# A change to a kernel

A Trainium2 kernel in raw Bass. Each change is traced through the code before it is run; then its result is given, and at the end why.

## The inputs

From the reference program:

~~~python
kernel_name = 'mk_xattn_seq_d1_seqx_r8_1d617c'
~~~

The reference program's inputs, by name, type and shape:

~~~text
x: float32 [64, 64, 256]
ctx_2048: float32 [64, 64, 256]
L0_xattn_ln1_w: float32 [256]
L0_xattn_ln1_b: float32 [256]
L0_xattn_ln2_w: float32 [256]
L0_xattn_ln2_b: float32 [256]
L0_xattn_maa_x: float32 [256]
L0_xattn_maa_w1: float32 [256, 160]
L0_xattn_maa_w2: float32 [5, 32, 256]
L0_xattn_maa_stack: float32 [5, 256]
L0_xattn_time_decay: float32 [256]
L0_xattn_decay_w1: float32 [256, 64]
L0_xattn_decay_w2: float32 [64, 256]
L0_xattn_faaaa: float32 [32, 8]
L0_xattn_Wr: float32 [256, 256]
L0_xattn_Wk: float32 [256, 256]
L0_xattn_Wv: float32 [256, 256]
L0_xattn_Wg: float32 [256, 256]
L0_xattn_Wo: float32 [256, 256]
L0_xattn_gn_w: float32 [256]
L0_xattn_gn_b: float32 [256]
L0_xattn_ffn_maa_k: float32 [256]
L0_xattn_ffn_maa_r: float32 [256]
L0_xattn_ffn_Wk: float32 [256, 256]
L0_xattn_ffn_Wr: float32 [256, 256]
L0_xattn_ffn_Wv: float32 [256, 256]
~~~

## The kernel

This version passes the check below. Parts that the changes do not touch are left out, as marked.

~~~python
from contextlib import ExitStack
import concourse.bass as bass
from concourse import mybir
F32 = mybir.dt.float32
ALU = mybir.AluOpType
ACT = mybir.ActivationFunctionType
B, L, E, H = 64, 64, 256, 32
S = E // H
LORA, DECAY = 32, 64
EPS = 1e-5
ROOT = 16
assert ROOT * ROOT == E
P = 128
FOLD, DFOLD = P // LORA, P // DECAY
HF = E // P
SEQS = [4, 6, 8, 8, 8, 8, 8, 8, 6]
FIRST = [sum(SEQS[:c]) for c in range(len(SEQS))]
NCH = len(SEQS)
NB = 8
T = NB * L
TT = T // P
assert sum(SEQS) == B and all(2 <= n <= NB and n * L % P == 0 for n in SEQS)
G4 = P // H
JH = S // G4
NQ = JH * HF
DVE_ORDER = [("a3", 3), ("mix4", 2), ("sc2", 3), ("sc3", 3), ("rs2", 3), ("rs3", 3), ("rk", 2), ("out", 4),
             ("att", 3), ("a0", 2), ("bonus", 2), ("cen", 3), ("shift", 1), ("sc0", 2), ("a1", 2), ("gate", 3),
             ("rs0", 2), ("mix0", 1), ("res", 3), ("mix1", 1), ("sc1", 2), ("mix2", 1), ("rs1", 2), ("a2", 2),
             ("mix3", 1), ("shift2", 3)]
PE_ORDER = [("P4", 2), ("W1", 1), ("X01", 1), ("WO", 3), ("S0", 2), ("X2", 1), ("P0", 1), ("X3", 1), ("S1", 2),
            ("T2", 3), ("P1", 1), ("X4", 1), ("RR", 3), ("D1", 1), ("KK", 3), ("D2", 1), ("P3", 1), ("Y2", 3),
            ("S2", 2), ("S3", 2), ("CB", 1), ("T1", 0), ("M", 2), ("VR", 2)]
ACT_ORDER = [("w", 2), ("r", 2), ("nrm", 1), ("xn", 1), ("sq", 3), ("rstd", 3), ("tg", 2), ("th", 1),
             ("st", 0), ("st2", 3), ("v", 1), ("nrm2", 3), ("xn2", 3), ("k", 1), ("rr", 3), ("thd", 1),
             ("kk", 3)]
POOL_ORDER = [("rd2", 4), ("s03", 3), ("ad3", 2), ("ad4", 2), ("rd1", 1), ("ad0", 1), ("s00", 2), ("ay", 4),
              ("s01", 2), ("s02", 2), ("ad1", 1)]
SP_ORDER = [("lx", 2), ("vst", 3), ("sx2", 5), ("vl0", 3), ("vl1", 3), ("lr", 4)]
LAGS = 5
ADDED = (0, 1, 3, 4)
MIXED = {0: 1, 1: 2, 3: 4, 4: 5}
FILL = 2
BY_DMA = (1, 3, 4)
VECS = ["ln1_w", "ln1_b", "ln2_w", "ln2_b", "maa_x", "maa0", "maa1", "maa2", "maa3", "maa4",
        "time_decay", "u", "gn_w", "gn_b", "ffn_k", "ffn_r"]
COL = {name: HF * n for n, name in enumerate(VECS)}
MIX_K, MIX_W, MIX_V, MIX_R, MIX_G = range(5)
MIXES = [MIX_V, MIX_K, MIX_W, MIX_R, MIX_G]
LARGE = ["Wv", "Wk", "Wr", "Wg", "Wo", "Fr", "Fk", "Fv"]
def extent(c):
    return SEQS[c], SEQS[c] * L, SEQS[c] * L // P
def build(nc, x, prev, s0, vecs, w1, w2, dw1, dw2, large, consts, out):
    vscr = nc.dram_tensor("v_scratch", [2, E * T], F32, kind="Internal").ap()
    with ExitStack() as ctx:
        def sb(name, shape):
            return ctx.enter_context(nc.sbuf_tensor(name, shape, F32))
        def sem(name):
            return ctx.enter_context(nc.semaphore(name))
        prev_sb = sb("prev_sb", [P, 2, HF, B])
        s0_sb = sb("s0_sb", [P, HF, S, B])
        vec_sb = sb("vec_sb", [P, HF * len(VECS)])
        w1_sb = sb("w1_sb", [P, HF, 5 * LORA])
        w2_sb, w24_sb = sb("w2_sb", [P, E]), sb("w24_sb", [P, FOLD, E])
        dw1_sb = sb("dw1_sb", [P, HF, DECAY])
        dw2_sb = sb("dw2_sb", [P, DFOLD, E])
        large_sb = sb("large_sb", [P, len(LARGE), HF, E])
        const_sb = sb("const_sb", [P, 2 * P + HF * P + HF * H])
        eps_sb = sb("eps_sb", [P, 1])
        eps_row = sb("eps_row", [P, 1])
        neg_half = sb("neg_half", [P, TT])
        ident = const_sb[:, 0:P]
        head_mean = const_sb[:, P:2 * P]
        sum_u_wide = const_sb[:, 2 * P:2 * P + HF * P].rearrange("p (a m) -> p a m", a=HF)
        sum_k = const_sb[:, 2 * P + HF * P:].rearrange("p (a m) -> p a m", a=HF)
        x_tok = sb("x_tok", [P, 2, TT, E])
        mean1 = sb("mean1", [P, TT])
        var1 = sb("var1", [P, TT])
        rs1 = sb("rs1", [P, TT])
        sh1 = sb("sh1", [P, TT])
        xhat = sb("xhat", [P, TT, E])
        xn = sb("xn", [P, 2, HF, T])
        sx = sb("sx", [P, HF, T])
        mix = sb("mix", [P, HF, T])
        th = sb("th", [P, 2, T])
# ... lines 85 to 91 left out
        bonus = sb("bonus", [P, 2, JH, T])
        vrep = sb("vrep", [P, HF, S * T])
        kv = sb("kv", [P, 2, G4, NB, L])
        att = sb("att", [P, JH, T])
        sq = sb("sq", [P, JH, T])
        rstd = sb("rstd", [P, T])
        xres = sb("xres", [P, TT, E])
        mean2 = sb("mean2", [P, TT])
        var2 = sb("var2", [P, TT])
        rs2 = sb("rs2", [P, TT])
        sh2 = sb("sh2", [P, TT])
        xn2 = sb("xn2", [P, HF, T])
        xk = sb("xk", [P, HF, T])
        xr = sb("xr", [P, HF, T])
        trr = sb("trr", [P, TT, E])
        ob = sb("ob", [P, TT, E])
        pa = ctx.enter_context(nc.psum_tensor("pa", [P, 2, T], F32))
        pb = ctx.enter_context(nc.psum_tensor("pb", [P, 2, T], F32))
        pc = ctx.enter_context(nc.psum_tensor("pc", [P, 2, T], F32))
        patt = ctx.enter_context(nc.psum_tensor("patt", [P, JH, T], F32))
        pc_tok = pc[:, :, :].rearrange("p a (t e) -> p (a t) e", e=E)
        in_const, in_vec, in_prev, in_w1, in_w2, in_dw, in_s0 = [
            sem(n) for n in ("in_const", "in_vec", "in_prev", "in_w1", "in_w2", "in_dw", "in_s0")]
        in_vk, in_rg, in_late = [sem(n) for n in ("in_vk", "in_rg", "in_late")]
        LARGE_PARTS = [(["Wv", "Wk"], in_vk), (["Wr", "Wg"], in_rg), (["Wo", "Fv"], in_late)]
# ... lines 117 to 121 left out
        mixed, rk_ready, bonus_ready, sg_ready = [sem(n) for n in ("mixed", "rk_ready", "bonus_ready", "sg_ready")]
        x5_ready = {n: sem(f"x5_ready{n}") for n in ADDED}
        x5_added = {n: sem(f"x5_added{n}") for n in ADDED}
        kv_ready, state_ready, rs_ready = [sem(n) for n in ("kv_ready", "state_ready", "rs_ready")]
        att_ready, cen_ready, scaled, y_ready, x2_ready = [sem(n) for n in ("att_ready", "cen_ready", "scaled", "y_ready", "x2_ready")]
        mean2_ready, var2_ready, xhat2_ready, sx2_ready, xk_ready, xr_ready = [sem(n) for n in ("mean2_ready", "var2_ready", "xhat2_ready", "sx2_ready", "xk_ready", "xr_ready")]
        gated, out_ready, u_put, fv_put, ln_put = [sem(n) for n in ("gated", "out_ready", "u_put", "fv_put", "ln_put")]
        x2_stored, y_added, squared1, squared2 = [sem(n) for n in ("x2_stored", "y_added", "squared1", "squared2")]
        xn_ready, th_ready, v_ready, k_ready, thd_ready, r_ready = [sem(n) for n in ("xn_ready", "th_ready", "v_ready", "k_ready", "thd_ready", "r_ready")]
        e_ready, w_ready, sq_ready, ln_ready, rstd_ready = [sem(n) for n in ("e_ready", "w_ready", "sq_ready", "ln_ready", "rstd_ready")]
        xn2_ready, trr_ready, relu_ready, kk_ready = [sem(n) for n in ("xn2_ready", "trr_ready", "relu_ready", "kk_ready")]
        t1_done, w1_done, x_done, pv_done, pk_done, d1_done, pr_done, d2_done, pg_done, cb_done = [
            sem(n) for n in ("t1_done", "w1_done", "x_done", "pv_done", "pk_done", "d1_done", "pr_done", "d2_done", "pg_done", "cb_done")]
        summed, mean_done, var_done, wo_done, t2_done, rr_done, kk_done, y2_done = [
            sem(n) for n in ("summed", "mean_done", "var_done", "wo_done", "t2_done", "rr_done", "kk_done", "y2_done")]
        rk, kk_buf, xhat2, sx2, e_buf = th, sq, ob, sq, mix
        def vec(name, half):
            return vec_sb[:, COL[name] + half:COL[name] + half + 1]
        def weight(name, kt):
            return large_sb[:, LARGE.index(name), kt, :]
        def whole(name):
            return large_sb[:, LARGE.index(name)].rearrange("p a e -> p (a e)")
        def by_seq(ap):
            return ap.rearrange("p (b t) -> p b t", t=L)
        v_in_half = [v_in, sem("v_in1")]
        def x5_slot(n):
            return n % 4
        def dma_adds(c, n):
            return c >= FILL and n in BY_DMA
        def wait_x5(engine, c, n):
            if dma_adds(c, n):
                engine.wait_ge(x5_added[n], 16 * (c + 1 - FILL))
            else:
                engine.wait_ge(x5_ready[n], min(c + 1, FILL) if n in BY_DMA else c + 1)
        def tokens(dram, c):
            n = extent(c)[1]
            return dram[FIRST[c] * L:FIRST[c] * L + n, :].rearrange("(t p) e -> p t e", p=P)
# ... lines 159 to 161 left out
            def scratch(c, p):
                n = extent(c)[1]
                return vscr[p, 0:E * n].rearrange("(h d t) -> h d t", h=H, d=S)
            def load_x(c, p):
                if c >= 2:
                    sp.wait_ge(xhat_ready, c - 1)
                sp.dma_start(x_tok[:, p, 0:extent(c)[2]], tokens(x, c)).then_inc(x_in[p], 16)
            def load_large(names, done):
                lo, hi = LARGE.index(names[0]), LARGE.index(names[-1]) + 1
                sp.dma_start(large_sb[:, lo:hi, :, :], large[:, lo:hi]).then_inc(done, 16)
            def load_next(c, p):
                if c >= 2:
                    load_x(c, p)
            def store_v(c, p):
                sp.wait_ge(v_ready, c + 1)
                for j in range(JH):
                    sp.dma_start(scratch(c, p)[:, G4 * j:G4 * (j + 1), :].rearrange("h d t -> d h t"),
                                 v_sb[:, j, 0:extent(c)[1]]).then_inc(v_stored, 16)
# ... lines 180 to 189 left out
            def load_res(c, p):
                if c >= 1:
                    sp.wait_ge(x2_stored, 16 * c)
                    sp.wait_ge(xhat2_ready, c)
                sp.dma_start(xres[:, 0:extent(c)[2], :], tokens(x, c)).then_inc(res_in, 16)
# ... lines 195 to 228 left out
        def _(pool):
            pool.memset(w_sb[:, :, :, :, 0:1], 0.0).then_inc(inited, 1)
            pool.memset(eps_sb[:, :], EPS).then_inc(inited, 1)
            pool.memset(eps_row[:, :], E * EPS).then_inc(inited, 1)
            pool.memset(neg_half[:, :], -0.5).then_inc(inited, 1)
            pool.wait_ge(inited, 4)
            def add_xn(c, n):
                if not dma_adds(c, n):
                    return
                pool.wait_ge(mixed, 5 * c + MIXED[n])
                nt = extent(c)[1]
                pool.dma_start(x5[:, x5_slot(n), :, 0:nt], xn[:, c % 2, :, 0:nt], accum_op=ALU.add).then_inc(x5_added[n], 16)
            def token_scale(c, var, rs, done, var_ready, used):
                pool.wait_ge(var_ready, c + 1)
                if c >= 1:
                    pool.wait_ge(used, c)
                n = extent(c)[2]
                pool.tensor_tensor(rs[:, 0:n], var[:, 0:n], neg_half[:, 0:n], ALU.pow).then_inc(done, 1)
            def put_s0(c, q):
                j, half = divmod(q, HF)
                if c > 0 or q >= 2:
                    pool.wait_ge(summed, NQ * c + q - 1)
                if c == 0 and q == 0:
                    pool.wait_ge(in_s0, 16)
                nb = extent(c)[0]
                pool.tensor_copy(kv[:, q % 2, :, 0:nb, 0],
                                 s0_sb[:, half, G4 * j:G4 * (j + 1), FIRST[c]:FIRST[c] + nb]).then_inc(s0_put, 1)
            def add_y(c):
                if c == NCH - 1:
                    return
                pool.wait_ge(gated, c + 1)
                pool.wait_ge(x2_stored, 16 * (c + 1))
                pool.dma_start(tokens(out, c), trr[:, 0:extent(c)[2], :], accum_op=ALU.add).then_inc(y_added, 16)
            stages = {
                "ay": add_y, **{f"ad{n}": (lambda c, n=n: add_xn(c, n)) for n in ADDED},
                "rd1": lambda c: token_scale(c, var1, rs1, scale1_ready, var1_ready, xhat_ready),
                "rd2": lambda c: token_scale(c, var2, rs2, scale2_ready, var2_ready, xhat2_ready),
                **{f"s0{q}": (lambda c, q=q: put_s0(c, q)) for q in range(NQ)}}
            for i in range(NCH + LAGS):
                for name, lag in POOL_ORDER:
                    if 0 <= i - lag < NCH:
                        stages[name](i - lag)
        @block.vector
        def _(dve):
            def a_shift(c, p):
                dve.wait_ge(xn_ready, c + 1)
                nb, n = extent(c)[0:2]
                seqs = [ap[:, :, 0:n].rearrange("p a (b t) -> p a b t", t=L) for ap in (sx, xn[:, c % 2])]
                if c == 0:
                    dve.wait_ge(in_prev, 16)
                dve.tensor_tensor(seqs[0][:, :, :, 0], prev_sb[:, 1, :, FIRST[c]:FIRST[c] + nb], seqs[1][:, :, :, 0], ALU.subtract)
                dve.tensor_tensor(seqs[0][:, :, :, 1:L], seqs[1][:, :, :, 0:L - 1], seqs[1][:, :, :, 1:L], ALU.subtract).then_inc(sx_ready, 1)
                dve.wait_ge(sx_ready, c + 1)
                if c >= 1:
                    dve.wait_ge(w1_done, c)
                    dve.wait_ge(w_ready, c)
                for a in range(HF):
                    ins = dve.scalar_tensor_tensor(out=mix[:, a, 0:n], in0=sx[:, a, 0:n], scalar=vec("maa_x", a),
                                                   in1=xn[:, p, a, 0:n], op0=ALU.mult, op1=ALU.add)
                ins.then_inc(mix_ready, 1)
            def mix_half(c, n, a, src):
                g, nt = MIXES[n], extent(c)[1]
                return dve.scalar_tensor_tensor(out=x5[:, x5_slot(n), a, 0:nt], in0=src[:, 0:nt], scalar=vec(f"maa{g}", a),
                                                in1=sx[:, a, 0:nt], op0=ALU.add, op1=ALU.mult)
            def add_xn(c, n):
                nt = extent(c)[1]
                if not dma_adds(c, n):
                    dve.wait_ge(mixed, 5 * c + MIXED[n])
                    dst = x5[:, x5_slot(n), :, 0:nt]
                    dve.tensor_tensor(dst, dst, xn[:, c % 2, :, 0:nt], ALU.add).then_inc(x5_ready[n], 1)
            def a_mix(c, p, n):
                dve.wait_ge(x_done, 4 * c + (4 if n == 4 else 1))
# ... lines 301 to 318 left out
            def a_rk(c, p):
                dve.wait_ge(r_ready, c + 1)
                dve.wait_ge(k_ready, c + 1)
                dve.wait_ge(x_done, 4 * (c + 1))
                n = extent(c)[1]
                dve.tensor_tensor(rk[:, :, 0:n], r_sb[:, p, :, 0:n], k_sb[:, p, :, 0:n], ALU.mult).then_inc(rk_ready, 1)
            def a_bonus(c, p):
                dve.wait_ge(cb_done, c + 1)
                if c >= 2:
                    dve.wait_ge(att_ready, c - 1)
                n = extent(c)[1]
                dve.tensor_tensor(bonus[:, p, :, 0:n], v_sb[:, :, 0:n], pb[:, 0:1, 0:n].broadcast_to([P, JH, n]), ALU.mult).then_inc(bonus_ready, 1)
            def b_products(c, p, q):
                j, half = divmod(q, HF)
                dve.wait_ge(k_ready, c + 1)
                dve.wait_ge(v_in_half[half], 16 * (c + 1))
                if c > 0 or q >= 2:
                    dve.wait_ge(summed, NQ * c + q - 1)
                nb, n = extent(c)[0:2]
                kk = by_seq(k_sb[:, p, half, 0:n])[:, :, 0:L - 1].unsqueeze(1).broadcast_to([P, G4, nb, L - 1])
                vv = vrep[:, half, 0:S * n].rearrange("p (d b t) -> p d b t", d=S, t=L)
                dve.tensor_tensor(kv[:, q % 2, :, 0:nb, 1:L], vv[:, G4 * j:G4 * (j + 1), :, 0:L - 1], kk, ALU.mult).then_inc(kv_ready, 1)
            def b_scan(c, p, q):
                dve.wait_ge(kv_ready, NQ * c + q + 1)
                dve.wait_ge(s0_put, NQ * c + q + 1)
                dve.wait_ge(w_ready, c + 1)
                nb = extent(c)[0]
                for d in range(G4):
                    flat = kv[:, q % 2, d, 0:nb].rearrange("p b t -> p (b t)")
                    ins = dve.tensor_tensor_scan(flat, w_sb[:, p, q % HF, 0:nb].rearrange("p b t -> p (b t)"), flat, 0.0, ALU.mult, ALU.add)
                ins.then_inc(state_ready, 1)
            def b_read(c, p, q):
                dve.wait_ge(state_ready, NQ * c + q + 1)
                dve.wait_ge(r_ready, c + 1)
                nb, n = extent(c)[0:2]
                flat = kv[:, q % 2, :, 0:nb].rearrange("p d b t -> p d (b t)")
                dve.tensor_tensor(flat, flat, r_sb[:, p, q % HF:q % HF + 1, 0:n].broadcast_to([P, G4, n]), ALU.mult).then_inc(rs_ready, 1)
            def c_att(c, p):
                dve.wait_ge(summed, NQ * (c + 1))
                if c >= 1:
                    dve.wait_ge(wo_done, c)
                dve.wait_ge(bonus_ready, c + 1)
                n = extent(c)[1]
                dve.tensor_tensor(att[:, :, 0:n], patt[:, :, 0:n], bonus[:, p, :, 0:n], ALU.add).then_inc(att_ready, 1)
            def c_center(c, p):
                dve.wait_ge(mean_done, c + 1)
                n = extent(c)[1]
                dve.tensor_tensor(att[:, :, 0:n], att[:, :, 0:n], pc[:, 0:1, 0:n].broadcast_to([P, JH, n]), ALU.subtract).then_inc(cen_ready, 1)
            def c_gate(c, p):
                dve.wait_ge(rstd_ready, c + 1)
                n = extent(c)[1]
                for j in range(JH):
                    ins = dve.scalar_tensor_tensor(out=att[:, j, 0:n], in0=att[:, j, 0:n], scalar=vec("gn_w", j),
                                                   in1=rstd[:, 0:n], op0=ALU.mult, op1=ALU.mult)
                ins.then_inc(scaled, 1)
                dve.wait_ge(scaled, c + 1)
                dve.wait_ge(sg_ready, c + 1)
                for j in range(JH):
                    ins = dve.scalar_tensor_tensor(out=att[:, j, 0:n], in0=att[:, j, 0:n], scalar=vec("gn_b", j),
                                                   in1=sg[:, p, j, 0:n], op0=ALU.add, op1=ALU.mult)
                ins.then_inc(y_ready, 1)
            def c_res(c, p):
                dve.wait_ge(wo_done, c + 1)
                dve.wait_ge(res_in, 16 * (c + 1))
                n = extent(c)[2]
                dve.tensor_tensor(xres[:, 0:n, :], xres[:, 0:n, :], pc_tok[:, 0:n], ALU.add).then_inc(x2_ready, 1)
            def c_shift(c, p):
                dve.wait_ge(xn2_ready, c + 1)
                nb, n = extent(c)[0:2]
                seqs = [ap[:, :, 0:n].rearrange("p a (b t) -> p a b t", t=L) for ap in (sx2, xn2)]
                dve.tensor_tensor(seqs[0][:, :, :, 0], prev_sb[:, 0, :, FIRST[c]:FIRST[c] + nb], seqs[1][:, :, :, 0], ALU.subtract)
                dve.tensor_tensor(seqs[0][:, :, :, 1:L], seqs[1][:, :, :, 0:L - 1], seqs[1][:, :, :, 1:L], ALU.subtract).then_inc(sx2_ready, 1)
                dve.wait_ge(sx2_ready, c + 1)
                for dst, name, done in ((xr, "ffn_r", xr_ready), (xk, "ffn_k", xk_ready)):
                    for a in range(HF):
                        ins = dve.scalar_tensor_tensor(out=dst[:, a, 0:n], in0=sx2[:, a, 0:n], scalar=vec(name, a),
                                                       in1=xn2[:, a, 0:n], op0=ALU.mult, op1=ALU.add)
                    ins.then_inc(done, 1)
            def c_out(c, p):
                dve.wait_ge(y2_done, c + 1)
                dve.wait_ge(trr_ready, c + 1)
                n = extent(c)[2]
                dve.scalar_tensor_tensor(out=trr[:, 0:n, :], in0=trr[:, 0:n, :], scalar=1.0, in1=pc_tok[:, 0:n],
                                         op0=ALU.add, op1=ALU.mult).then_inc(gated, 1)
                if c == NCH - 1:
                    dve.wait_ge(gated, c + 1)
                    dve.wait_ge(t2_done, c + 1)
                    dve.tensor_tensor(ob[:, 0:n, :], trr[:, 0:n, :], xres[:, 0:n, :], ALU.add).then_inc(out_ready, 1)
            dve.wait_ge(in_vec, 16)
            stages = {
# ... lines 409 to 411 left out
                **{f"a{q}": (lambda c, p, q=q: b_products(c, p, q)) for q in range(NQ)},
                **{f"sc{q}": (lambda c, p, q=q: b_scan(c, p, q)) for q in range(NQ)},
                **{f"rs{q}": (lambda c, p, q=q: b_read(c, p, q)) for q in range(NQ)},
                "att": c_att, "cen": c_center, "gate": c_gate, "res": c_res, "shift2": c_shift, "out": c_out}
            for i in range(NCH + LAGS):
                for name, lag in DVE_ORDER:
                    if 0 <= i - lag < NCH:
                        stages[name](i - lag, (i - lag) % 2)
        @block.scalar
        def _(act):
            def moments(c, src, mean, var, scratch, mean_ready, squared, var_ready, used):
                if c >= 1:
                    act.wait_ge(used, c)
# ... lines 425 to 433 left out
            def a_moments(c, p):
                act.wait_ge(x_in[p], 16 * (c // 2 + 1))
                if c >= 1:
                    act.wait_ge(t1_done, c)
                moments(c, x_tok[:, p], mean1, var1, xhat, mean1_ready, squared1, var1_ready, xhat_ready)
            def c_moments(c, p):
                act.wait_ge(x2_ready, c + 1)
                if c >= 1:
                    act.wait_ge(t2_done, c)
                moments(c, xres, mean2, var2, xhat2, mean2_ready, squared2, var2_ready, xhat2_ready)
# ... lines 444 to 453 left out
            def a_norm(c, p):
                normalize(c, x_tok[:, p], mean1, rs1, sh1, xhat, scale1_ready, shift1_ready, xhat_ready)
            def c_norm(c, p):
                normalize(c, xres, mean2, rs2, sh2, xhat2, scale2_ready, shift2_ready, xhat2_ready)
# ... lines 458 to 468 left out
            def put_u():
                act.wait_ge(in_const, 16)
                for a in range(HF):
                    ins = act.activation(sum_u_wide[:, a], sum_u_wide[:, a], ACT.Copy, scale=vec("u", a))
                ins.then_inc(u_put, 1)
# ... lines 474 to 489 left out
            def a_k(c, p):
                act.wait_ge(pk_done, c + 1)
                if c >= 2:
                    act.wait_ge(kv_ready, NQ * (c - 1))
                n = extent(c)[1]
                act.activation(k_sb[:, p, :, 0:n], pa[:, :, 0:n], ACT.Copy).then_inc(k_ready, 1)
            def a_thd(c, p):
                act.wait_ge(d1_done, c + 1)
                nf = extent(c)[1] // DFOLD
                act.activation(thd[:, 0:nf], pa[:, 0, 0:nf], ACT.Tanh).then_inc(thd_ready, 1)
# ... lines 500 to 505 left out
            def a_w(c, p):
# ... lines 507 to 514 left out
                if c >= 2:
                    act.wait_ge(state_ready, NQ * (c - 1))
                if c < 2:
                    act.wait_ge(inited, 4)
                act.activation(w_sb[:, p, :, 0:nb, 1:L],
                               e_buf[:, :, 0:n].rearrange("p a (b t) -> p a b t", t=L)[:, :, :, 0:L - 1],
                               ACT.Exp, scale=-1.0).then_inc(w_ready, 1)
            def a_gate(c, p):
                act.wait_ge(pg_done, c + 1)
                if c >= 2:
                    act.wait_ge(y_ready, c - 1)
                n = extent(c)[1]
                act.activation(sg[:, p, :, 0:n], pa[:, :, 0:n], ACT.Silu).then_inc(sg_ready, 1)
            def c_sq(c, p):
                act.wait_ge(cen_ready, c + 1)
                n = extent(c)[1]
                act.activation(sq[:, :, 0:n], att[:, :, 0:n], ACT.Square).then_inc(sq_ready, 1)
            def c_rstd(c, p):
                act.wait_ge(var_done, c + 1)
                if c >= 1:
                    act.wait_ge(scaled, c)
                n = extent(c)[1]
                act.activation(rstd[:, 0:n], pc[:, 1, 0:n], ACT.Ln, bias=eps_sb[:, 0:1]).then_inc(ln_ready, 1)
                act.wait_ge(ln_ready, c + 1)
                act.activation(rstd[:, 0:n], rstd[:, 0:n], ACT.Exp, scale=-0.5).then_inc(rstd_ready, 1)
            def c_xn(c, p):
                act.wait_ge(t2_done, c + 1)
                if c >= 1:
                    act.wait_ge(xk_ready, c)
                n = extent(c)[1]
                for a in range(HF):
                    ins = act.activation(xn2[:, a, 0:n], pc[:, a, 0:n], ACT.Identity, bias=vec("ln2_b", a), scale=vec("ln2_w", a))
                ins.then_inc(xn2_ready, 1)
            def c_rr(c, p):
                act.wait_ge(rr_done, c + 1)
                if c == 0:
                    act.wait_ge(in_late, 16)
                    act.activation(whole("Fv"), whole("Fv"), ACT.Copy, scale=0.5).then_inc(fv_put, 1)
                else:
                    act.wait_ge(y_added, 16 * c)
                n = extent(c)[2]
                act.activation(trr[:, 0:n, :], pc_tok[:, 0:n], ACT.Tanh, scale=0.5).then_inc(trr_ready, 1)
            def c_kk(c, p):
                act.wait_ge(kk_done, c + 1)
                if c >= 1:
                    act.wait_ge(y2_done, c)
                n = extent(c)[1]
                act.activation(kk_buf[:, :, 0:n], pc[:, :, 0:n], ACT.Relu).then_inc(relu_ready, 1)
                act.wait_ge(relu_ready, c + 1)
                act.activation(kk_buf[:, :, 0:n], kk_buf[:, :, 0:n], ACT.Square).then_inc(kk_ready, 1)
            act.wait_ge(in_vec, 16)
            for name in ("ln1_w", "ln2_w"):
                both = vec_sb[:, COL[name]:COL[name] + HF]
                ins = act.activation(both, both, ACT.Copy, scale=float(ROOT))
            ins.then_inc(ln_put, 1)
            act.wait_ge(ln_put, 1)
            act.wait_ge(inited, 4)
            stages = {
                "st": a_moments, "st2": c_moments, "nrm": a_norm, "xn": a_xn, "th": a_tanh, "v": a_v, "k": a_k, "thd": a_thd, "r": a_r, "w": a_w, "tg": a_gate,
                "sq": c_sq, "rstd": c_rstd, "nrm2": c_norm, "xn2": c_xn, "rr": c_rr, "kk": c_kk}
# ... lines 575 to 579 left out
        def _(pe):
            def transposes(c, dst, src, done):
                for a in range(HF):
                    for t in range(extent(c)[2]):
                        ins = pe.transpose(dst[:, a, t * P:(t + 1) * P], src[:, t, a * P:(a + 1) * P], ident)
                ins.then_inc(done, 1)
# ... lines 586 to 591 left out
            def project_tok(c, w, src, done):
                for t in range(extent(c)[2]):
                    for a in range(HF):
                        ins = pe.matmul(pc_tok[:, t], src[:, a, t * P:(t + 1) * P], w(a), start=(a == 0), stop=(a == HF - 1))
                ins.then_inc(done, 1)
            def t1(c, p):
                pe.wait_ge(xhat_ready, c + 1)
                if c >= 1:
                    pe.wait_ge(r_ready, c)
                transposes(c, pa, xhat, t1_done)
# ... lines 602 to 616 left out
            def lora_half(c, n, a, dst):
                g, nt = MIXES[n], extent(c)[1]
                rows = slice(g * LORA, (g + 1) * LORA)
                return pe.matmul(dst[:, 0:nt], w2_sb[rows, a * P:(a + 1) * P], th[rows, 0, 0:nt], start=True, stop=True)
# ... lines 621 to 631 left out
            def x23(c, p, a):
                pe.wait_ge(mixed, 5 * c + 2 + a)
                lora_half(c, 2, a, pb[:, 0])
                lora_half(c, 3, a, pb[:, 1]).then_inc(x_done, 1)
# ... lines 636 to 643 left out
            def p_unit(c, p, n, name, freed, done):
                wait_x5(pe, c, n)
                if c == 0 and n in (0, 3):
                    pe.wait_ge(in_vk if n == 0 else in_rg, 16)
                if freed is not None:
                    pe.wait_ge(freed, c + 1)
                if n == 4 and c + 1 < NCH:
                    pe.wait_ge(xn_ready, c + 2)
                project(c, pa, lambda a: weight(name, a), x5[:, x5_slot(n)], done)
# ... lines 653 to 684 left out
                for a in range(HF):
                    ins = pe.matmul(pb[:, 0, 0:n], sum_u_wide[:, a, :], rk[:, a, 0:n], start=(a == 0), stop=(a == HF - 1))
                ins.then_inc(cb_done, 1)
            def sums(c, p, q):
                j, half = divmod(q, HF)
                pe.wait_ge(rs_ready, NQ * c + q + 1)
                if q == 0 and c >= 1:
                    pe.wait_ge(att_ready, c)
                nb, n = extent(c)[0:2]
                for d in range(G4):
                    ins = pe.matmul(patt[d * H:(d + 1) * H, j, 0:n], sum_k[:, half, :],
                                    kv[:, q % 2, d, 0:nb].rearrange("p b t -> p (b t)"), start=(half == 0), stop=(half == HF - 1))
                ins.then_inc(summed, 1)
            def mean(c, p):
                pe.wait_ge(att_ready, c + 1)
                if c >= 1:
                    pe.wait_ge(gated, c)
                n = extent(c)[1]
                for j in range(JH):
                    ins = pe.matmul(pc[:, 0, 0:n], head_mean, att[:, j, 0:n], start=(j == 0), stop=(j == JH - 1))
                ins.then_inc(mean_done, 1)
            def var(c, p):
                pe.wait_ge(sq_ready, c + 1)
                n = extent(c)[1]
                for j in range(JH):
                    ins = pe.matmul(pc[:, 1, 0:n], head_mean, sq[:, j, 0:n], start=(j == 0), stop=(j == JH - 1))
                ins.then_inc(var_done, 1)
            def wo(c, p):
                if c == 0:
                    pe.wait_ge(in_late, 16)
                pe.wait_ge(y_ready, c + 1)
                project_tok(c, lambda a: weight("Wo", a), att, wo_done)
            def t2(c, p):
                pe.wait_ge(xhat2_ready, c + 1)
                transposes(c, pc, xhat2, t2_done)
            def rr(c, p):
                pe.wait_ge(xr_ready, c + 1)
                project_tok(c, lambda a: weight("Fr", a), xr, rr_done)
            def kk(c, p):
                pe.wait_ge(xk_ready, c + 1)
                pe.wait_ge(trr_ready, c + 1)
                project(c, pc, lambda a: weight("Fk", a), xk, kk_done)
            def y2(c, p):
                pe.wait_ge(kk_ready, c + 1)
                if c == 0:
                    pe.wait_ge(fv_put, 1)
                project_tok(c, lambda a: weight("Fv", a), kk_buf, y2_done)
            pe.wait_ge(in_const, 16)
            stages = {
# ... lines 734 to 737 left out
                "P3": lambda c, p: p_unit(c, p, 3, "Wr", thd_ready, pr_done),
                "P4": lambda c, p: p_unit(c, p, 4, "Wg", r_ready, pg_done),
                **{f"S{q}": (lambda c, p, q=q: sums(c, p, q)) for q in range(NQ)},
                "M": mean, "VR": var, "WO": wo, "T2": t2, "RR": rr, "KK": kk, "Y2": y2}
            for i in range(NCH + LAGS):
                for name, lag in PE_ORDER:
                    if 0 <= i - lag < NCH:
                        stages[name](i - lag, (i - lag) % 2)
def kernel(x, ctx_2048, **w):
# ... lines 747 to 750 left out
    x, state = np.asarray(x), np.asarray(ctx_2048)
    def halves(a):
        return np.ascontiguousarray(a.reshape(HF, P, -1).transpose(1, 0, 2))
    def dh(a):
        return a.reshape(*a.shape[:-1], H, S).swapaxes(-1, -2).reshape(a.shape)
# ... lines 756 to 774 left out
    head_mean = (rows[:, None] % H == rows[None, :] % H) / np.float32(S)
# ... lines 776 to 782 left out
    for name in list(arrays):
        a = np.ascontiguousarray(arrays.pop(name))
        arrays["in_" + name] = a
        args.append(nc.dram_tensor("in_" + name, a.shape, F32, kind="ExternalInput").ap())
    args.append(nc.dram_tensor("out", (B * L, E), F32, kind="ExternalOutput").ap())
# ... lines 788 to 791 left out
~~~

## The check

Each version is built for the chip and then run in the instruction-level simulator with its race detector on. The run must end, and the outputs must be finite and agree with the reference within bounds. A version can fail by a data race, a semaphore race, a deadlock, NaN or inf, wrong values, a read of memory that it has not written, or a refusal by the build. The simulator fills memory that was never written with NaN and refuses most reads of bytes that still belong to an earlier tile.

## Change 1, to the kernel above

~~~diff
--- before.py
+++ after.py
@@ -24,12 +24,12 @@
 JH = S // G4
 NQ = JH * HF
 DVE_ORDER = [("a3", 3), ("mix4", 2), ("sc2", 3), ("sc3", 3), ("rs2", 3), ("rs3", 3), ("rk", 2), ("out", 4),
-             ("att", 3), ("a0", 2), ("bonus", 2), ("cen", 3), ("shift", 1), ("sc0", 2), ("a1", 2), ("gate", 3),
+             ("a0", 2), ("bonus", 2), ("shift", 1), ("sc0", 2), ("a1", 2), ("gate", 3),
              ("rs0", 2), ("mix0", 1), ("res", 3), ("mix1", 1), ("sc1", 2), ("mix2", 1), ("rs1", 2), ("a2", 2),
              ("mix3", 1), ("shift2", 3)]
-PE_ORDER = [("P4", 2), ("W1", 1), ("X01", 1), ("WO", 3), ("S0", 2), ("X2", 1), ("P0", 1), ("X3", 1), ("S1", 2),
+PE_ORDER = [("P4", 2), ("W1", 1), ("X01", 1), ("WO", 3), ("BO", 2), ("S0", 2), ("X2", 1), ("P0", 1), ("X3", 1), ("S1", 2),
             ("T2", 3), ("P1", 1), ("X4", 1), ("RR", 3), ("D1", 1), ("KK", 3), ("D2", 1), ("P3", 1), ("Y2", 3),
-            ("S2", 2), ("S3", 2), ("CB", 1), ("T1", 0), ("M", 2), ("VR", 2)]
+            ("S2", 2), ("S3", 2), ("CB", 1), ("T1", 0), ("VR", 2)]
 ACT_ORDER = [("w", 2), ("r", 2), ("nrm", 1), ("xn", 1), ("sq", 3), ("rstd", 3), ("tg", 2), ("th", 1),
              ("st", 0), ("st2", 3), ("v", 1), ("nrm2", 3), ("xn2", 3), ("k", 1), ("rr", 3), ("thd", 1),
              ("kk", 3)]
@@ -46,6 +46,7 @@
 COL = {name: HF * n for n, name in enumerate(VECS)}
 MIX_K, MIX_W, MIX_V, MIX_R, MIX_G = range(5)
 MIXES = [MIX_V, MIX_K, MIX_W, MIX_R, MIX_G]
+SHIFT_VECS = ["past_w", "past_b", "now_w", "now_b"]
 LARGE = ["Wv", "Wk", "Wr", "Wg", "Wo", "Fr", "Fk", "Fv"]
 def extent(c):
     return SEQS[c], SEQS[c] * L, SEQS[c] * L // P
@@ -59,24 +60,22 @@
         prev_sb = sb("prev_sb", [P, 2, HF, B])
         s0_sb = sb("s0_sb", [P, HF, S, B])
         vec_sb = sb("vec_sb", [P, HF * len(VECS)])
+        shift_sb = sb("shift_sb", [P, 2 * HF * len(SHIFT_VECS)])
         w1_sb = sb("w1_sb", [P, HF, 5 * LORA])
         w2_sb, w24_sb = sb("w2_sb", [P, E]), sb("w24_sb", [P, FOLD, E])
         dw1_sb = sb("dw1_sb", [P, HF, DECAY])
         dw2_sb = sb("dw2_sb", [P, DFOLD, E])
         large_sb = sb("large_sb", [P, len(LARGE), HF, E])
         const_sb = sb("const_sb", [P, 2 * P + HF * P + HF * H])
-        eps_sb = sb("eps_sb", [P, 1])
-        eps_row = sb("eps_row", [P, 1])
-        neg_half = sb("neg_half", [P, TT])
+        filled = sb("filled", [P, 2 + TT])
+        eps_sb, eps_row, neg_half = filled[:, 0:1], filled[:, 1:2], filled[:, 2:2 + TT]
         ident = const_sb[:, 0:P]
         head_mean = const_sb[:, P:2 * P]
         sum_u_wide = const_sb[:, 2 * P:2 * P + HF * P].rearrange("p (a m) -> p a m", a=HF)
         sum_k = const_sb[:, 2 * P + HF * P:].rearrange("p (a m) -> p a m", a=HF)
         x_tok = sb("x_tok", [P, 2, TT, E])
-        mean1 = sb("mean1", [P, TT])
-        var1 = sb("var1", [P, TT])
-        rs1 = sb("rs1", [P, TT])
-        sh1 = sb("sh1", [P, TT])
+        stats1 = sb("stats1", [P, 4, TT])
+        mean1, var1, rs1, sh1 = [stats1[:, i] for i in range(4)]
         xhat = sb("xhat", [P, TT, E])
         xn = sb("xn", [P, 2, HF, T])
         sx = sb("sx", [P, HF, T])
@@ -96,13 +95,12 @@
         sq = sb("sq", [P, JH, T])
         rstd = sb("rstd", [P, T])
         xres = sb("xres", [P, TT, E])
-        mean2 = sb("mean2", [P, TT])
-        var2 = sb("var2", [P, TT])
-        rs2 = sb("rs2", [P, TT])
-        sh2 = sb("sh2", [P, TT])
-        xn2 = sb("xn2", [P, HF, T])
+        stats2 = sb("stats2", [P, 4, TT])
+        mean2, var2, rs2, sh2 = [stats2[:, i] for i in range(4)]
+        past_r = sb("past_r", [P, HF, T])
         xk = sb("xk", [P, HF, T])
         xr = sb("xr", [P, HF, T])
+        prev_k = sb("prev_k", [P, HF, B])
         trr = sb("trr", [P, TT, E])
         ob = sb("ob", [P, TT, E])
         pa = ctx.enter_context(nc.psum_tensor("pa", [P, 2, T], F32))
@@ -123,20 +121,25 @@
         x5_ready = {n: sem(f"x5_ready{n}") for n in ADDED}
         x5_added = {n: sem(f"x5_added{n}") for n in ADDED}
         kv_ready, state_ready, rs_ready = [sem(n) for n in ("kv_ready", "state_ready", "rs_ready")]
-        att_ready, cen_ready, scaled, y_ready, x2_ready = [sem(n) for n in ("att_ready", "cen_ready", "scaled", "y_ready", "x2_ready")]
-        mean2_ready, var2_ready, xhat2_ready, sx2_ready, xk_ready, xr_ready = [sem(n) for n in ("mean2_ready", "var2_ready", "xhat2_ready", "sx2_ready", "xk_ready", "xr_ready")]
+        bonus_put, scaled, y_ready, x2_ready = [sem(n) for n in ("bonus_put", "scaled", "y_ready", "x2_ready")]
+        mean2_ready, var2_ready, xhat2_ready, xk_ready, xr_ready = [sem(n) for n in ("mean2_ready", "var2_ready", "xhat2_ready", "xk_ready", "xr_ready")]
+        prev_put, now_k_ready, now_r_ready, rest_ready, past_ready = [sem(n) for n in ("prev_put", "now_k_ready", "now_r_ready", "rest_ready", "past_ready")]
         gated, out_ready, u_put, fv_put, ln_put = [sem(n) for n in ("gated", "out_ready", "u_put", "fv_put", "ln_put")]
+        wv_summed, wv_centered, s0_summed, s0_centered = [sem(n) for n in ("wv_summed", "wv_centered", "s0_summed", "s0_centered")]
         x2_stored, y_added, squared1, squared2 = [sem(n) for n in ("x2_stored", "y_added", "squared1", "squared2")]
         xn_ready, th_ready, v_ready, k_ready, thd_ready, r_ready = [sem(n) for n in ("xn_ready", "th_ready", "v_ready", "k_ready", "thd_ready", "r_ready")]
         e_ready, w_ready, sq_ready, ln_ready, rstd_ready = [sem(n) for n in ("e_ready", "w_ready", "sq_ready", "ln_ready", "rstd_ready")]
-        xn2_ready, trr_ready, relu_ready, kk_ready = [sem(n) for n in ("xn2_ready", "trr_ready", "relu_ready", "kk_ready")]
+        trr_ready, relu_ready, kk_ready = [sem(n) for n in ("trr_ready", "relu_ready", "kk_ready")]
         t1_done, w1_done, x_done, pv_done, pk_done, d1_done, pr_done, d2_done, pg_done, cb_done = [
             sem(n) for n in ("t1_done", "w1_done", "x_done", "pv_done", "pk_done", "d1_done", "pr_done", "d2_done", "pg_done", "cb_done")]
-        summed, mean_done, var_done, wo_done, t2_done, rr_done, kk_done, y2_done = [
-            sem(n) for n in ("summed", "mean_done", "var_done", "wo_done", "t2_done", "rr_done", "kk_done", "y2_done")]
-        rk, kk_buf, xhat2, sx2, e_buf = th, sq, ob, sq, mix
+        summed, var_done, wo_done, t2_done, rr_done, kk_done, y2_done = [
+            sem(n) for n in ("summed", "var_done", "wo_done", "t2_done", "rr_done", "kk_done", "y2_done")]
+        rk, kk_buf, xhat2, past_k, e_buf, prev_r = th, sq, ob, sq, mix, prev_sb[:, 0]
         def vec(name, half):
             return vec_sb[:, COL[name] + half:COL[name] + half + 1]
+        def shift_vec(kind, name, half):
+            n = 2 * SHIFT_VECS.index(kind) + "rk".index(name)
+            return shift_sb[:, HF * n + half:HF * n + half + 1]
         def weight(name, kt):
             return large_sb[:, LARGE.index(name), kt, :]
         def whole(name):
@@ -249,7 +252,7 @@
                 if c > 0 or q >= 2:
                     pool.wait_ge(summed, NQ * c + q - 1)
                 if c == 0 and q == 0:
-                    pool.wait_ge(in_s0, 16)
+                    pool.wait_ge(s0_centered, HF)
                 nb = extent(c)[0]
                 pool.tensor_copy(kv[:, q % 2, :, 0:nb, 0],
                                  s0_sb[:, half, G4 * j:G4 * (j + 1), FIRST[c]:FIRST[c] + nb]).then_inc(s0_put, 1)
@@ -270,6 +273,26 @@
                         stages[name](i - lag)
         @block.vector
         def _(dve):
+            def center_wv():
+                dve.wait_ge(in_vk, 16)
+                for a in range(HF):
+                    wv = weight("Wv", a).rearrange("p (d h) -> p d h", h=H)
+                    total = rstd[:, a * H:(a + 1) * H]
+                    dve.tensor_reduce(out=total, in_=wv.rearrange("p d h -> p h d"), axis=mybir.AxisListType.X,
+                                      op=ALU.add).then_inc(wv_summed, 1)
+                    dve.wait_ge(wv_summed, a + 1)
+                    dve.scalar_tensor_tensor(out=wv, in0=total.unsqueeze(1).broadcast_to([P, S, H]), scalar=-1.0 / S,
+                                             in1=wv, op0=ALU.mult, op1=ALU.add).then_inc(wv_centered, 1)
+            def center_s0():
+                dve.wait_ge(in_s0, 16)
+                for a in range(HF):
+                    state = s0_sb[:, a]
+                    total = rstd[:, (a + 1) * B:(a + 2) * B]
+                    dve.tensor_reduce(out=total, in_=state.rearrange("p d b -> p b d"), axis=mybir.AxisListType.X,
+                                      op=ALU.add).then_inc(s0_summed, 1)
+                    dve.wait_ge(s0_summed, a + 1)
+                    dve.scalar_tensor_tensor(out=state, in0=total.unsqueeze(1).broadcast_to([P, S, B]), scalar=-1.0 / S,
+                                             in1=state, op0=ALU.mult, op1=ALU.add).then_inc(s0_centered, 1)
             def a_shift(c, p):
                 dve.wait_ge(xn_ready, c + 1)
                 nb, n = extent(c)[0:2]
@@ -286,6 +309,8 @@
                     ins = dve.scalar_tensor_tensor(out=mix[:, a, 0:n], in0=sx[:, a, 0:n], scalar=vec("maa_x", a),
                                                    in1=xn[:, p, a, 0:n], op0=ALU.mult, op1=ALU.add)
                 ins.then_inc(mix_ready, 1)
+                if c == 0:
+                    center_wv()
             def mix_half(c, n, a, src):
                 g, nt = MIXES[n], extent(c)[1]
                 return dve.scalar_tensor_tensor(out=x5[:, x5_slot(n), a, 0:nt], in0=src[:, 0:nt], scalar=vec(f"maa{g}", a),
@@ -325,11 +350,13 @@
             def a_bonus(c, p):
                 dve.wait_ge(cb_done, c + 1)
                 if c >= 2:
-                    dve.wait_ge(att_ready, c - 1)
+                    dve.wait_ge(bonus_put, c - 1)
                 n = extent(c)[1]
                 dve.tensor_tensor(bonus[:, p, :, 0:n], v_sb[:, :, 0:n], pb[:, 0:1, 0:n].broadcast_to([P, JH, n]), ALU.mult).then_inc(bonus_ready, 1)
             def b_products(c, p, q):
                 j, half = divmod(q, HF)
+                if c == 0 and q == 0:
+                    center_s0()
                 dve.wait_ge(k_ready, c + 1)
                 dve.wait_ge(v_in_half[half], 16 * (c + 1))
                 if c > 0 or q >= 2:
@@ -353,22 +380,13 @@
                 nb, n = extent(c)[0:2]
                 flat = kv[:, q % 2, :, 0:nb].rearrange("p d b t -> p d (b t)")
                 dve.tensor_tensor(flat, flat, r_sb[:, p, q % HF:q % HF + 1, 0:n].broadcast_to([P, G4, n]), ALU.mult).then_inc(rs_ready, 1)
-            def c_att(c, p):
-                dve.wait_ge(summed, NQ * (c + 1))
-                if c >= 1:
-                    dve.wait_ge(wo_done, c)
-                dve.wait_ge(bonus_ready, c + 1)
-                n = extent(c)[1]
-                dve.tensor_tensor(att[:, :, 0:n], patt[:, :, 0:n], bonus[:, p, :, 0:n], ALU.add).then_inc(att_ready, 1)
-            def c_center(c, p):
-                dve.wait_ge(mean_done, c + 1)
-                n = extent(c)[1]
-                dve.tensor_tensor(att[:, :, 0:n], att[:, :, 0:n], pc[:, 0:1, 0:n].broadcast_to([P, JH, n]), ALU.subtract).then_inc(cen_ready, 1)
             def c_gate(c, p):
                 dve.wait_ge(rstd_ready, c + 1)
+                if c >= 1:
+                    dve.wait_ge(wo_done, c)
                 n = extent(c)[1]
                 for j in range(JH):
-                    ins = dve.scalar_tensor_tensor(out=att[:, j, 0:n], in0=att[:, j, 0:n], scalar=vec("gn_w", j),
+                    ins = dve.scalar_tensor_tensor(out=att[:, j, 0:n], in0=patt[:, j, 0:n], scalar=vec("gn_w", j),
                                                    in1=rstd[:, 0:n], op0=ALU.mult, op1=ALU.mult)
                 ins.then_inc(scaled, 1)
                 dve.wait_ge(scaled, c + 1)
@@ -382,18 +400,25 @@
                 dve.wait_ge(res_in, 16 * (c + 1))
                 n = extent(c)[2]
                 dve.tensor_tensor(xres[:, 0:n, :], xres[:, 0:n, :], pc_tok[:, 0:n], ALU.add).then_inc(x2_ready, 1)
+            def put_prev():
+                dve.wait_ge(in_prev, 16)
+                for a in range(HF):
+                    ins = dve.tensor_scalar(out=prev_k[:, a], in0=prev_sb[:, 0, a], scalar1=vec("ffn_k", a), scalar2=None, op0=ALU.mult)
+                ins.then_inc(prev_put, 1)
+                dve.wait_ge(prev_put, 1)
+                for a in range(HF):
+                    ins = dve.tensor_scalar(out=prev_r[:, a], in0=prev_sb[:, 0, a], scalar1=vec("ffn_r", a), scalar2=None, op0=ALU.mult)
+                ins.then_inc(prev_put, 1)
             def c_shift(c, p):
-                dve.wait_ge(xn2_ready, c + 1)
+                if c == 0:
+                    put_prev()
+                    dve.wait_ge(prev_put, 2)
                 nb, n = extent(c)[0:2]
-                seqs = [ap[:, :, 0:n].rearrange("p a (b t) -> p a b t", t=L) for ap in (sx2, xn2)]
-                dve.tensor_tensor(seqs[0][:, :, :, 0], prev_sb[:, 0, :, FIRST[c]:FIRST[c] + nb], seqs[1][:, :, :, 0], ALU.subtract)
-                dve.tensor_tensor(seqs[0][:, :, :, 1:L], seqs[1][:, :, :, 0:L - 1], seqs[1][:, :, :, 1:L], ALU.subtract).then_inc(sx2_ready, 1)
-                dve.wait_ge(sx2_ready, c + 1)
-                for dst, name, done in ((xr, "ffn_r", xr_ready), (xk, "ffn_k", xk_ready)):
-                    for a in range(HF):
-                        ins = dve.scalar_tensor_tensor(out=dst[:, a, 0:n], in0=sx2[:, a, 0:n], scalar=vec(name, a),
-                                                       in1=xn2[:, a, 0:n], op0=ALU.mult, op1=ALU.add)
-                    ins.then_inc(done, 1)
+                for now, before, first, made, done in ((xr, past_r, prev_r, now_r_ready, xr_ready), (xk, past_k, prev_k, now_k_ready, xk_ready)):
+                    dve.wait_ge(made, c + 1)
+                    now, before = [ap[:, :, 0:n].rearrange("p a (b t) -> p a b t", t=L) for ap in (now, before)]
+                    dve.tensor_tensor(now[:, :, :, 0], now[:, :, :, 0], first[:, :, FIRST[c]:FIRST[c] + nb], ALU.add)
+                    dve.tensor_tensor(now[:, :, :, 1:L], now[:, :, :, 1:L], before[:, :, :, 0:L - 1], ALU.add).then_inc(done, 1)
             def c_out(c, p):
                 dve.wait_ge(y2_done, c + 1)
                 dve.wait_ge(trr_ready, c + 1)
@@ -412,7 +437,7 @@
                 **{f"a{q}": (lambda c, p, q=q: b_products(c, p, q)) for q in range(NQ)},
                 **{f"sc{q}": (lambda c, p, q=q: b_scan(c, p, q)) for q in range(NQ)},
                 **{f"rs{q}": (lambda c, p, q=q: b_read(c, p, q)) for q in range(NQ)},
-                "att": c_att, "cen": c_center, "gate": c_gate, "res": c_res, "shift2": c_shift, "out": c_out}
+                "gate": c_gate, "res": c_res, "shift2": c_shift, "out": c_out}
             for i in range(NCH + LAGS):
                 for name, lag in DVE_ORDER:
                     if 0 <= i - lag < NCH:
@@ -526,9 +551,11 @@
                 n = extent(c)[1]
                 act.activation(sg[:, p, :, 0:n], pa[:, :, 0:n], ACT.Silu).then_inc(sg_ready, 1)
             def c_sq(c, p):
-                act.wait_ge(cen_ready, c + 1)
-                n = extent(c)[1]
-                act.activation(sq[:, :, 0:n], att[:, :, 0:n], ACT.Square).then_inc(sq_ready, 1)
+                act.wait_ge(summed, NQ * (c + 1))
+                if c >= 1:
+                    act.wait_ge(y2_done, c)
+                n = extent(c)[1]
+                act.activation(sq[:, :, 0:n], patt[:, :, 0:n], ACT.Square).then_inc(sq_ready, 1)
             def c_rstd(c, p):
                 act.wait_ge(var_done, c + 1)
                 if c >= 1:
@@ -540,11 +567,15 @@
             def c_xn(c, p):
                 act.wait_ge(t2_done, c + 1)
                 if c >= 1:
-                    act.wait_ge(xk_ready, c)
-                n = extent(c)[1]
-                for a in range(HF):
-                    ins = act.activation(xn2[:, a, 0:n], pc[:, a, 0:n], ACT.Identity, bias=vec("ln2_b", a), scale=vec("ln2_w", a))
-                ins.then_inc(xn2_ready, 1)
+                    act.wait_ge(rr_done, c)
+                    act.wait_ge(kk_done, c)
+                    act.wait_ge(y2_done, c)
+                n = extent(c)[1]
+                for now, before, name, done in ((xr, past_r, "r", now_r_ready), (xk, past_k, "k", now_k_ready)):
+                    for a in range(HF):
+                        act.activation(before[:, a, 0:n], pc[:, a, 0:n], ACT.Identity, bias=shift_vec("past_b", name, a), scale=shift_vec("past_w", name, a))
+                        ins = act.activation(now[:, a, 0:n], pc[:, a, 0:n], ACT.Identity, bias=shift_vec("now_b", name, a), scale=shift_vec("now_w", name, a))
+                    ins.then_inc(done, 1)
             def c_rr(c, p):
                 act.wait_ge(rr_done, c + 1)
                 if c == 0:
@@ -568,6 +599,18 @@
                 ins = act.activation(both, both, ACT.Copy, scale=float(ROOT))
             ins.then_inc(ln_put, 1)
             act.wait_ge(ln_put, 1)
+            for name in "rk":
+                for a in range(HF):
+                    act.activation(shift_vec("past_w", name, a), vec("ffn_" + name, a), ACT.Copy, scale=vec("ln2_w", a))
+                    ins = act.activation(shift_vec("past_b", name, a), vec("ffn_" + name, a), ACT.Copy, scale=vec("ln2_b", a))
+            ins.then_inc(past_ready, 1)
+            act.wait_ge(past_ready, 1)
+            for name in "rk":
+                for a in range(HF):
+                    act.activation(shift_vec("now_w", name, a), shift_vec("past_w", name, a), ACT.Identity, scale=-1.0, bias=vec("ln2_w", a))
+                    ins = act.activation(shift_vec("now_b", name, a), shift_vec("past_b", name, a), ACT.Identity, scale=-1.0, bias=vec("ln2_b", a))
+            ins.then_inc(rest_ready, 1)
+            act.wait_ge(rest_ready, 1)
             act.wait_ge(inited, 4)
             stages = {
                 "st": a_moments, "st2": c_moments, "nrm": a_norm, "xn": a_xn, "th": a_tanh, "v": a_v, "k": a_k, "thd": a_thd, "r": a_r, "w": a_w, "tg": a_gate,
@@ -645,6 +688,8 @@
                 wait_x5(pe, c, n)
                 if c == 0 and n in (0, 3):
                     pe.wait_ge(in_vk if n == 0 else in_rg, 16)
+                if c == 0 and n == 0:
+                    pe.wait_ge(wv_centered, HF)
                 if freed is not None:
                     pe.wait_ge(freed, c + 1)
                 if n == 4 and c + 1 < NCH:
@@ -685,26 +730,26 @@
                 for a in range(HF):
                     ins = pe.matmul(pb[:, 0, 0:n], sum_u_wide[:, a, :], rk[:, a, 0:n], start=(a == 0), stop=(a == HF - 1))
                 ins.then_inc(cb_done, 1)
+            def bonus_in(c, p):
+                pe.wait_ge(bonus_ready, c + 1)
+                if c >= 1:
+                    pe.wait_ge(scaled, c)
+                n = extent(c)[1]
+                for j in range(JH):
+                    ins = pe.matmul(patt[:, j, 0:n], ident, bonus[:, p, j, 0:n], start=True, stop=False)
+                ins.then_inc(bonus_put, 1)
             def sums(c, p, q):
                 j, half = divmod(q, HF)
                 pe.wait_ge(rs_ready, NQ * c + q + 1)
-                if q == 0 and c >= 1:
-                    pe.wait_ge(att_ready, c)
                 nb, n = extent(c)[0:2]
                 for d in range(G4):
                     ins = pe.matmul(patt[d * H:(d + 1) * H, j, 0:n], sum_k[:, half, :],
-                                    kv[:, q % 2, d, 0:nb].rearrange("p b t -> p (b t)"), start=(half == 0), stop=(half == HF - 1))
+                                    kv[:, q % 2, d, 0:nb].rearrange("p b t -> p (b t)"), start=False, stop=(half == HF - 1))
                 ins.then_inc(summed, 1)
-            def mean(c, p):
-                pe.wait_ge(att_ready, c + 1)
-                if c >= 1:
-                    pe.wait_ge(gated, c)
-                n = extent(c)[1]
-                for j in range(JH):
-                    ins = pe.matmul(pc[:, 0, 0:n], head_mean, att[:, j, 0:n], start=(j == 0), stop=(j == JH - 1))
-                ins.then_inc(mean_done, 1)
             def var(c, p):
                 pe.wait_ge(sq_ready, c + 1)
+                if c >= 1:
+                    pe.wait_ge(gated, c)
                 n = extent(c)[1]
                 for j in range(JH):
                     ins = pe.matmul(pc[:, 1, 0:n], head_mean, sq[:, j, 0:n], start=(j == 0), stop=(j == JH - 1))
@@ -718,6 +763,7 @@
                 pe.wait_ge(xhat2_ready, c + 1)
                 transposes(c, pc, xhat2, t2_done)
             def rr(c, p):
+                pe.wait_ge(now_k_ready, c + 1)
                 pe.wait_ge(xr_ready, c + 1)
                 project_tok(c, lambda a: weight("Fr", a), xr, rr_done)
             def kk(c, p):
@@ -738,7 +784,7 @@
                 "P3": lambda c, p: p_unit(c, p, 3, "Wr", thd_ready, pr_done),
                 "P4": lambda c, p: p_unit(c, p, 4, "Wg", r_ready, pg_done),
                 **{f"S{q}": (lambda c, p, q=q: sums(c, p, q)) for q in range(NQ)},
-                "M": mean, "VR": var, "WO": wo, "T2": t2, "RR": rr, "KK": kk, "Y2": y2}
+                "BO": bonus_in, "VR": var, "WO": wo, "T2": t2, "RR": rr, "KK": kk, "Y2": y2}
             for i in range(NCH + LAGS):
                 for name, lag in PE_ORDER:
                     if 0 <= i - lag < NCH:
~~~

### Trace

1. Hunks in order.
- Orders: DVE loses `att` and `cen`. PE gains `BO` (lag 2) after `WO` and loses `M`.
- `SHIFT_VECS`, `shift_sb` [P,16]. `eps_sb`, `eps_row`, `neg_half` become views of `filled`; the statistics become views of `stats1` and `stats2`. `past_r` replaces `xn2`; `prev_k` is new.
- Semaphores: `att_ready`, `cen_ready`, `sx2_ready`, `xn2_ready`, `mean_done` go and ten come. `past_k` aliases `sq`; `prev_r` is `prev_sb[:, 0]`.
- Pool `put_s0` waits `s0_centered`. DVE gains `center_wv` and `center_s0`, with sums in `rstd`. `a_bonus` waits `bonus_put`. `c_gate` reads `patt`. `put_prev` and a new `c_shift` appear.
- ACT: `c_sq` reads `patt`, `c_xn` writes four results, and a prologue fills `shift_sb`.
- PE: `p_unit` waits `wv_centered`, `bonus_in` is added, `sums` uses `start=False`, `var` waits `gated`, `rr` waits `now_k_ready`.

2. Space. Growth is 64 B (`shift_sb`) plus 512 B (`prev_k`), less whatever padding the merged small tensors save. The total is large (`vrep` alone is 32 KiB), and lines 85 to 91 hide `x5`, `w_sb`, `k_sb` and others, so it cannot be formed. This remains a residual risk. PSUM stays 4 x 2 banks. Net semaphores are +5.

3. Views. `stats1[:, i]` is [P,4] and `rs[:, 0:n]` with n at most 4 fits. `filled[:, 2:6]` is `neg_half`. The three memsets cover all six columns, and pool and ACT wait `inited` 4. `moments` and `normalize` are partly left out; they receive the same shapes.

4. Is the mean truly zero once `mean` is gone? Columns of `Wv` are (d h), as `dh` swaps to S,H. `center_wv` views `p (d h)` and reduces over d, then adds -1/8 of the total. So v has zero sum over d per head. `s0_sb[:, a]` is [P,S,B] and is reduced over its S. The scan multiplies each d by the same `w_sb` and adds `vv*kk` with the same kk per d. The r multiply and `sum_k` are also common to all d. The bonus is v times one `pb` row broadcast over j, with the head sum common to d. Hence `patt` is centered, and `sq` through `head_mean` is the variance. The algebra closes.

5. Scratch in `rstd`: `center_wv` uses columns 0:32 and 32:64; `center_s0` uses 64:128 and 128:192. They are disjoint and within 512. Each reduce increments `wv_summed` or `s0_summed`, and the DVE waits a+1 before reading, which matters because the Trainium skill's VectorE page says the drain does not protect a same-engine read after write. ACT first writes `rstd` after `var_done` 1, which follows `summed` 4, `rs_ready`, the scan, `s0_put` and `s0_centered` 2. For the Wv totals, PE waits `wv_centered` 2 at `P0`, earlier in its queue. No race.

6. Can `center_s0` deadlock the pool? In iteration 2 pool does `rd1`(1) and then `s00`(0), waiting `s0_centered` 2. DVE reaches `a0`(0) after `mix4`(0), `rk`(0). These need ACT `r`(0) and PE `X4`(0), neither behind pool's `s00`. `center_s0` precedes the product wait. `P0`(0) needs `center_wv`, run in `a_shift`(0), which needs only `W1`-free work and the load. The load's issuing lines are left out.

7. `patt` accumulation. `bonus_in` does `patt[:, j, 0:n]`, ident, `start=True`, for j 0 and 1, each its own bank, all 128 partitions. Then q=0,1 (j=0) and q=2,3 (j=1) add with `start=False` in each 32-partition quadrant on the same columns 0:n. Could a start clear another open group? Only `bonus_in` starts there, once per bank per chunk, before `S0`(c) in the PE queue. Bits are set over all quadrants, so all four sums add. Layout of `bonus` (d,h on partitions, j) equals that of `patt[d*H...]`. Correct values.

8. `patt` reuse. Readers of chunk c-1 are ACT `c_sq` and the first loop of `c_gate`. `BO`(c) waits `scaled` c; `c_sq`(c-1) is covered by `sq_ready` c, which PE waited in `VR`(c-1). `c_sq`(c) waits `summed` 4(c+1), so no PE write overlaps it. `c_gate` waits `rstd_ready`, after `c_sq`. No bank collision. Operands: one PSUM input `patt`, one SBUF input `rstd`; legal.

9. Does `BO` close a cycle? PE iteration c+2: `WO`(c-1) needs gate(c-1), in DVE iteration c+2 after `a0`(c), `bonus`(c), `shift`(c+1), `sc0`(c), `a1`(c). bonus(c) needs `CB`(c), PE iteration c+1, and `bonus_put` c-1, i.e. `BO`(c-2). `a1`(c) needs `summed` 4c, from `S3`(c-1), iteration c+1. gate needs `VR`(c-1), iteration c+1. So `WO` completes, and `BO` finds `bonus_ready` c+1 and `scaled` c. First trip c=0: only `bonus_ready` 1, from DVE iteration 2, before which nothing needs PE past `BO`. Last c=8: DVE bonus(8) runs in iteration 10; same shape.

10. `VR`(c), at the end of PE iteration c+2, waits `sq_ready` c+1 and `gated` c. ACT reaches `sq`(c) in iteration c+3 after w, r(c+1) and nrm, xn(c+2); `T1`(c+2) is placed before `VR`. `S3`(c) needs `rs3`(c), DVE iteration c+3, behind `mix4`(c+1), whose `X4`(c+1) is earlier on PE. `gated` c is out(c-1), behind `rk`(c+1), whose `r_ready` comes from ACT before `sq`; `Y2`(c-1) is earlier on PE. ACT's `y2_done` c is likewise earlier. No cycle.

11. `pc`. `VR` writes bank 1 after `gated` c, so the previous `c_out` is finished. `WO` overwrites both banks after `y_ready`, which follows ACT's Ln read. `c_xn` reads `pc` eight times; `now_r_ready` could release `rr` too early, yet `rr` waits `now_k_ready` c+1, the last read. Closed.

12. `att` is first written by `c_gate` with `wo_done` c. The bonus buffer is reused after `bonus_put` c-1, meaning `BO`(c-2) read the same parity.

13. `sq` lives as squares, then `past_k`, then `kk_buf`. `c_xn`(c) writes after `t2_done`, issued behind `VR`(c); matmuls complete in order per the Trainium skill's TensorE page. DVE reads `past_k`, then `xk_ready`, `kk_done`, then `c_kk` writes. `c_sq`(c+1) waits `y2_done` c+1. Ordered.

14. `past_r`, `xr`, `xk`. Overwrite at chunk c waits `rr_done` c, `kk_done` c. DVE's read of `past_r` precedes `xr_ready`, hence `rr_done`. `c_shift` adds in place in disjoint columns 0 and 1:L, each written by ACT before `made` c+1.

15. Coefficients: past_w = f*w, now_w = w - f*w, likewise b, with w already scaled by 16 and `ln_put` waited. now + past shifted + f*prev equals xn2 + f*(shifted - xn2). Indices reach 2*7+1=15. `past_ready` and `rest_ready` fence reads. `put_prev` makes `prev_k` first, waits `prev_put` 1, then scales `prev_sb[:, 0]` in place; `prev_put` 2 is waited before use. `a_shift` reads only `prev_sb[:, 1]`.

16. Weighing. The riskiest access is the `start=False` accumulation onto the bonus, closed by `BO` issuing before `S0` and waiting `scaled` c. No printed line gives a fault. What remains is SBUF space and any left-out line that leaned on a removed wait. The forecast is a pass.

Verdict before the run: it passes the check (chance of passing: 84 in 100).

### Result

The version passed the check.

## Why change 1 passed

A near version failed with a data race:

~~~text
PsumBankConflict: PSUM bank conflict (core 0): PE WRITE(pc) and the earlier Activation READ(pc) both use PSUM bank 4, partitions 0-31, and nothing orders them: the earlier instruction is Activation instruction #115 and engine PE is only synchronized with Activation instructions through #113.
Prior Instruction I-1630 : ACT Activation out=[dt.float32@xk_set:[[1024, 128], [1, 256]]] in=[dt.float32@pc_set:[[1024, 128], [1, 256]], dt.float32@shift_sb_set+14:[[16, 128], [1, 1]], dt.float32@shift_sb_set+10:[[16, 128], [1, 1]], 0] func=ActivationFunctionType.Identity 
[cut]
~~~

From that version to this one:

~~~diff
--- before.py
+++ after.py
@@ -764,4 +764,5 @@
                 transposes(c, pc, xhat2, t2_done)
             def rr(c, p):
+                pe.wait_ge(now_k_ready, c + 1)
                 pe.wait_ge(xr_ready, c + 1)
                 project_tok(c, lambda a: weight("Fr", a), xr, rr_done)
~~~

The easiest break is `pc` in the FFN hand-off. `c_xn` reads `pc` eight times in two groups of four. It increments `now_r_ready` after the first group and `now_k_ready` after the second. `c_shift` raises `xr_ready` from `now_r_ready` alone, so `xr_ready` can arrive while the second group still reads `pc`. `rr` then overwrites `pc` through `pc_tok`. Only `pe.wait_ge(now_k_ready, c + 1)` orders that write.

The near version lacks this line. Its message names a PE write of `pc` against ACT #115, with PE synchronized only through #113. #115 writes `xk` with shift columns 14 and 10, which are `now_b` and `now_w` for "k", half 0. #113 fits the last "r" activation, the one carrying the increment. With 256 columns it is likely chunk 0. The PE writer is likely `rr`.

In the kernel before the change, `xn2_ready` was raised after every `pc` read and preceded `xr_ready`, so `xr_ready` alone protected the bank.

The rule comes from the message and the Trainium skill's PSUM page: two engines must not use one bank and quadrant at once.

The bonus seed also holds. `BO` alone uses `start=True` in each `patt` bank, and it waits `scaled`.

On a chip. No chip run of this version is shown, and a pass in the simulator leaves that open.

The trace in hindsight. The forecast was right. Step 11 decided it: it asked whether `now_r_ready` could release `rr` too early and closed the doubt with the `now_k_ready` wait, exactly the line the near version lacks. The recounts agree: ten new semaphores less five, coefficient columns up to 15, `rstd` scratch in 0:192, eight `pc` reads. The pass settles step 2's open doubt about SBUF space and the risk of left-out lines leaning on removed waits, as far as the simulator goes. Steps 2, 3 and 6 rested partly on left-out lines. Step 16 ranked the `BO` accumulation as riskiest; step 11's access is the one a near run shows failing. No second fault was named.

To carry over. When one completion signal over several reads of a PSUM tensor is split in two, check that the next engine to write those banks waits for the signal after the last read, not only for the data it consumes.
